# A change to a kernel

A Trainium2 kernel in Tile for eight cores. Each change is traced through the code before it is run; then its result is given, and at the end why.

## The inputs

The reference program's inputs, by name, type and shape, before any split over the cores:

~~~text
L0_attn_hidden_states: bfloat16 [4, 1024, 256]
L0_attn_queries: bfloat16 [4, 64, 256]
L0_attn_combiners: bfloat16 [4, 256, 64]
L0_ffn_W1: bfloat16 [8, 256, 1024]
L0_ffn_b1: bfloat16 [8, 1024]
L0_ffn_W2: bfloat16 [8, 1024, 256]
L0_ffn_b2: bfloat16 [8, 256]
L0_ffn_Wr: bfloat16 [256, 8]
L0_ffn_br: bfloat16 [8]
L0_c: bfloat16 [4, 256]
L0_wmod: bfloat16 [256, 1536]
L1_attn_w0: bfloat16 [256, 1024]
L1_attn_w1: bfloat16 [1024, 256]
L1_attn_w2: bfloat16 [256, 1024]
L1_ffn_router_w: bfloat16 [8, 256]
L1_ffn_expert_weights: bfloat16 [8, 256, 256]
L1_c: bfloat16 [4, 256]
L1_wmod: bfloat16 [256, 1536]
~~~

## The kernel

This version passes the check below. Parts that the changes do not touch are left out, as marked.

~~~python
import concourse.bass as bass
from concourse import mybir
from concourse.libnrt import get_dma_mask_from_physical, logical_to_physical_core_id
BF = mybir.dt.bfloat16
F32 = mybir.dt.float32
ALU = mybir.AluOpType
ACT = mybir.ActivationFunctionType
AX = mybir.AxisListType
GROUPS = [list(range(8))]
CAP = 56
def input_shard_spec():
    b = ("core_a", "core_b")
    return {
        "L0_attn_hidden_states": (b, None, None),
        "L0_c": (b, None),
        "L1_c": (b, None),
    }
def kernel(tc, ins, outs):
    nc = tc.nc
    with tc.sbuf_pool(name="flag", bufs=1) as fp:
        ok = fp.tile([128, 1], mybir.dt.int32, name="ok")
        with tc.sbuf_pool(name="cst", bufs=1) as cp, tc.sbuf_pool(name="wk", bufs=2) as wk, tc.psum_pool(
# ... lines 23 to 32 left out
def _emit(tc, nc, ins, outs, cp, wk, pp, ok):
    V, S, T, P, SY = nc.vector, nc.scalar, nc.tensor, nc.gpsimd, nc.sync
    def ct(shape, dt, name, tag=None):
        return cp.tile(shape, dt, name=name, tag=tag or name)
    def wt(shape, dt, name, bufs=2):
        return wk.tile(shape, dt, name=name, bufs=bufs)
    PS = {"w": 3, "y": 1, "acc": 2, "sm": 2}
    def ps(tag, shape, dt=F32):
        return pp.tile(shape, dt, name=f"ps_{tag}", tag=tag, bufs=PS[tag])
    def bc(ap, dims, shape):
        for d in dims:
            ap = ap.unsqueeze(d)
        return ap.to_broadcast(shape)
# ... lines 46 to 74 left out
    for e in range(8):
        w = ct([128, 2, 1024], BF, f"W1_{e}")
        SY.dma_start(w[:], ins["L0_ffn_W1"][e, :, :].rearrange("(k p) h -> p k h", p=128))
        W1.append(w)
        w = ct([128, 8, 256], BF, f"W2_{e}")
        SY.dma_start(w[:], ins["L0_ffn_W2"][e, :, :].rearrange("(f p) d -> p f d", p=128))
        W2.append(w)
    wmod[1] = ct([128, 2, 1536], BF, "wmod1", tag="wmod0")
    SY.dma_start(wmod[1][:], ins["L1_wmod"][:, :].rearrange("(k p) f -> p k f", p=128))
# ... lines 84 to 89 left out
    EW = ct([128, 2, 8, 256], BF, "EW")
# ... lines 91 to 110 left out
    def late_consts():
        P.iota(iota_i[:], pattern=[[1, 64]], base=0, channel_multiplier=0)
        P.tensor_copy(iota8[:], iota_i[:, 0:8])
        P.tensor_scalar(iotas[:], iota_i[:], 1.0, None, op0=ALU.add)
        P.memset(iotas[:, CAP:64], -1.0)
        P.affine_select(out=triu[:], in_=ones[:], compare_op=ALU.is_ge, fill=0.0, base=0, pattern=[[1, 128]], channel_multiplier=-1)
    def later_consts():
        P.tensor_scalar(nident[:], ident[:], -1.0, None, op0=ALU.mult)
        P.memset(PT[:], 1.0)
        P.memset(sel[:], 1.0)
        P.affine_select(out=sel[:], in_=sel[:], compare_op=ALU.is_equal, fill=0.0, base=0, pattern=[[-1, 8], [0, 128]], channel_multiplier=1)
# ... lines 122 to 127 left out
    PT = ct([128, 8], F32, "PT")
# ... lines 129 to 139 left out
    QT = ct([128, 2, 256], BF, "QT")
    QD = ct([128, 2, 256], BF, "QD")
# ... lines 142 to 157 left out
    def mods_mm(L, v0, tag):
        pc = ps(tag, [128, 3, 2])
        for v_ in range(3):
            for ch in range(2):
                o = (v0 + v_) * 256 + ch * 128
                for k in range(2):
                    T.matmul(pc[:, v_, ch : ch + 1], wmod[L][:, k, o : o + 128], cs[:, 2 * L + k : 2 * L + k + 1], start=k == 0, stop=k == 1)
        return pc
    def mods_col(L, v0, pc):
        c = col[L]
        V.tensor_copy(c[:, v0 : v0 + 3, :], pc[:])
        V.tensor_scalar(c[:, v0 + 1, :], c[:, v0 + 1, :], 1.0, None, op0=ALU.add)
        g = c[:, v0 + 2, :]
        sg = wt([128, 2], F32, "sg")
        ab = wt([128, 2], F32, "ab")
        V.tensor_scalar(sg[:], g, 0.0, 2.0, op0=ALU.is_ge, op1=ALU.mult)
        V.scalar_tensor_tensor(ab[:], g, -1.0, g, op0=ALU.mult, op1=ALU.max)
        V.tensor_scalar(ab[:], ab[:], 0.25, None, op0=ALU.max)
        V.scalar_tensor_tensor(g, sg[:], -1.0, ab[:], op0=ALU.add, op1=ALU.mult)
    def mods_col_pool(L, v0, pc):
        c = col[L]
        S.copy(c[:, v0 : v0 + 3, :], pc[:])
        g = c[:, v0 + 2, :]
        gp, gl, gh = (wt([128, 2], F32, f"gate{i}") for i in range(3))
        P.tensor_scalar(gh[:], g, 0.25, None, op0=ALU.max)
        P.tensor_scalar(gl[:], g, -0.25, None, op0=ALU.min)
        P.tensor_scalar(gp[:], g, 0.0, None, op0=ALU.is_ge)
        P.tensor_tensor(gh[:], gh[:], gl[:], op=ALU.subtract)
        P.tensor_tensor(gh[:], gh[:], gp[:], op=ALU.mult)
        P.tensor_tensor(g, gh[:], gl[:], op=ALU.add)
        P.tensor_scalar(c[:, v0 + 1, :], c[:, v0 + 1, :], 1.0, None, op0=ALU.add)
    def gate_diag(L, v0):
        dg = wt([128, 2, 128], F32, "dg")
        for ch in range(2):
            P.tensor_scalar(dg[:, ch, :], ident[:], col[L][:, v0 + 2, ch : ch + 1], None, op0=ALU.mult)
        return dg
    def gate_bc(dg, lhs, dst, tag):
        pg = ps(tag, [128, 256])
        T.matmul(pg[:], lhs[:], dg[:].rearrange("p a b -> p (a b)"), start=True, stop=True)
        S.copy(dst, pg[:])
    def stats(i, src):
        V.bn_stats(st[:, i, :], src)
    def lnorm1(i, eng):
        dst, src = xn[:, i, :, 0:128], x_all[:, i, :].rearrange("p (c f) -> p c f", c=2)
        if eng == "s":
            S.activation(dst, src, ACT.Identity, bias=nma[:, i : i + 1], scale=ra[:, i : i + 1])
        else:
            V.tensor_scalar(dst, src, ra[:, i : i + 1], nma[:, i : i + 1], op0=ALU.mult, op1=ALU.add)
# ... lines 206 to 288 left out
    for pr_ in range(2):
        pm = ps("w", [128, 128])
        pms.append(pm)
        sl = slice(pr_ * 128, (pr_ + 1) * 128)
        n = 0
# ... lines 294 to 302 left out
        dst = pas[i // 2][:, (i % 2) * 256 : (i % 2) * 256 + 256]
        for ch in range(2):
            T.matmul(dst[:, ch * 128 : (ch + 1) * 128], hT[:, ch, i * 128 : (i + 1) * 128], Mb[:, ch, :], start=False, stop=True, skip_group_check=True)
    def warm(n, tag, pd=None):
        pd = ps(tag, [128, 512]) if pd is None else pd
        for _ in range(n):
            T.matmul(pd[:], ident[:], x_warm, start=True, stop=True)
        return pd
    x_warm = x_all[:, 0:2, :].rearrange("p n f -> p (n f)")
    def ln_stats(srcs, key):
        st_ = wt([128, 2, 6], F32, "st" + key)
        mv_ = wt([128, 2, 2], F32, "mv" + key)
        return st_, mv_
    def ln_rs(mv_, key):
        ve_ = wt([128, 2], F32, "ve" + key)
        V.tensor_scalar(ve_[:], mv_[:, :, 1], 1e-5, None, op0=ALU.add)
        r_ = wt([128, 2], F32, "r" + key)
        P.tensor_tensor(r_[:], ve_[:], mhalf[:, 0:2], op=ALU.pow)
        return r_
    def ln_apply(srcs, mv_, r_, xdst, key):
        nm = wt([128, 2], F32, "nm" + key)
        V.scalar_tensor_tensor(nm[:], mv_[:, :, 0], -1.0, r_[:], op0=ALU.mult, op1=ALU.mult)
        V.tensor_scalar(xdst[:, 0, :], srcs[0], r_[:, 0:1], nm[:, 0:1], op0=ALU.mult, op1=ALU.add)
        S.activation(xdst[:, 1, :], srcs[1], ACT.Identity, bias=nm[:, 1:2], scale=r_[:, 1:2])
    def ln_pre(srcs, key):
        st_, mv_ = ln_stats(srcs, key)
        for i in range(2):
            V.bn_stats(st_[:, i, :], srcs[i])
        for i in range(2):
            V.bn_aggr(mv_[:, i, :], st_[:, i, :])
        return mv_, ln_rs(mv_, key)
    def tr_half(xsrc):
        pts_ = []
        for ch in range(2):
            pt = ps("sm", [128, 256], BF)
            for t in range(2):
                T.transpose(pt[:, t * 128 : (t + 1) * 128], xsrc[:, t, ch * 128 : (ch + 1) * 128], ident[:])
            pts_.append(pt)
        return pts_
    def mod_half(pt, hT_, D, s, both=False):
        V.tensor_scalar(hT_[:, 0, :], pt[0][:], D[:, 0:1], s[:, 0:1], op0=ALU.mult, op1=ALU.add)
        if both:
            V.tensor_scalar(hT_[:, 1, :], pt[1][:], D[:, 1:2], s[:, 1:2], op0=ALU.mult, op1=ALU.add)
            return
        S.activation(hT_[:, 1, :], pt[1][:], ACT.Identity, bias=s[:, 1:2], scale=D[:, 1:2])
    def top2(lg, name):
        mx = wt([128, 2, 8], F32, "mx" + name)
        ix = wt([128, 2, 8], mybir.dt.uint32, "ix" + name)
        for i in range(2):
            V.max(mx[:, i, :], lg[:, i, :])
        for i in range(2):
            V.max_index(ix[:, i, :], mx[:, i, :], lg[:, i, :])
        oh = wt([128, 2, 2, 8], F32, "oh" + name)
        V.tensor_tensor(oh[:], bc(iota8[:], [1, 1], [128, 2, 2, 8]), bc(ix[:, :, 0:2], [3], [128, 2, 2, 8]), op=ALU.is_equal)
        return mx, [oh[:, :, 0, :], oh[:, :, 1, :]]
    gb0 = gbc[0][:, 1, :]
    brb = ct([1, 8], F32, "brb")
    b1T = ct([128, 64], F32, "b1T")
    b2g = ct([8, 256], BF, "b2g")
    hidb = [ct([128, 8, 2, 64], BF, f"hid{i}") for i in range(3)]
    mxc = ct([128, 2], F32, "mxc")
    xh1 = [ct([128, 2, 256], BF, f"xn1_{h}") for h in range(2)]
    pass_src = [[pas[h][:, t * 256 : t * 256 + 256] for t in range(2)] for h in range(2)]
    moe_in = [None, None]
    pbr = ps("sm", [1, 8])
    for k in range(2):
        T.matmul(pbr[:], sbT[:, k : k + 1], wr0[:, k, :], start=k == 0, stop=False)
    T.matmul(pbr[:], ones[0:1, 0:1], br0[:], start=False, stop=True)
    pb1 = ps("w", [128, 64], BF)
    T.transpose(pb1[:], b1r[:], ident[0:64, 0:64])
    pgb = ps("y", [128, 256])
    T.matmul(pgb[:], onesf[:], dgb[:].rearrange("p a b -> p (a b)"), start=True, stop=True)
    warm(6, "w")
    lna = [ln_pre(pass_src[0], "b"), None]
    S.copy(x1[:, 0:2, :].rearrange("p n f -> p (n f)"), pas[0][:])
    lna[1] = ln_pre(pass_src[1], "b")
    V.tensor_copy(brb[:], pbr[:])
    ln_apply([x1[:, 0, :], x1[:, 1, :]], *lna[0], xh1[0], "b")
    for hb in hidb:
        P.memset(hb[:, :, :, CAP:64], 0.0)
    def prep0(h):
        xh = xh1[h]
        wtag = "sm" if h else "w"
        pt = tr_half(xh)
        xT = wt([128, 2, 256], BF, "xT", bufs=1)
        V.tensor_copy(xT[:, 0, :], pt[0][:])
        S.copy(xT[:, 1, :], pt[1][:])
        yield
        pl = ps("sm", [128, 2, 8])
        for t in range(2):
            T.matmul(pl[:, t, :], onesf[0:1, :], brb[:], start=True, stop=False)
            for k in range(2):
                T.matmul(pl[:, t, :], xT[:, k, t * 128 : (t + 1) * 128], Wrm[:, k, :], start=False, stop=k == 1)
        yield
        mx, oh = top2(pl, "0")
        mask = wt([128, 2, 8], BF, "mask")
        V.tensor_tensor(mask[:], oh[0], oh[1], op=ALU.add)
        if h:
            yield
            yield
        pcu = ps("sm", [128, 2, 8])
        T.matmul(pcu[:], triu[:], mask[:], start=True, stop=True)
        d = wt([128, 2], F32, "d")
        V.tensor_tensor(d[:], mx[:, :, 1], mx[:, :, 0], op=ALU.subtract)
        S.activation(d[:], d[:], ACT.Tanh, scale=0.5)
        yield
        cm = ct([128, 2, 8], F32, f"cm{h}")
        V.tensor_tensor(cm[:], pcu[:], mask[:], op=ALU.mult)
        Sm = ct([128, 8, 2, 64], BF, f"Sm{h}")
        for t in range(2):
            V.tensor_tensor(Sm[:, :, t, :], bc(iotas[:], [1], [128, 8, 64]), bc(cm[:, t, :], [2], [128, 8, 64]), op=ALU.is_equal)
            if h:
                yield
        xs = ct([128, 2, 8, 2, CAP], BF, f"xs{h}")
        for t in range(2):
            for ch in range(2):
                px = ps("y" if h == 0 and t == 1 and ch == 1 else wtag, [128, 8, CAP])
                T.matmul(px[:], xh[:, t, ch * 128 : (ch + 1) * 128], Sm[:, :, t, 0:CAP], start=True, stop=True)
                if ch == 0:
                    V.tensor_scalar(xs[:, ch, :, t, :], px[:], Db0[:, ch : ch + 1], sb0[:, ch : ch + 1], op0=ALU.mult, op1=ALU.add)
                else:
                    S.activation(xs[:, ch, :, t, :], px[:], ACT.Identity, bias=sb0[:, ch : ch + 1], scale=Db0[:, ch : ch + 1])
                if h:
                    yield
        moe_in[h] = [xs, None, None]
        if h == 0:
            yield
        w = wt([128, 2, 2], F32, "w12")
        V.tensor_scalar(w[:, :, 0], d[:], -0.5, 0.5, op0=ALU.mult, op1=ALU.add)
        V.tensor_scalar(w[:, :, 1], d[:], 0.5, 0.5, op0=ALU.mult, op1=ALU.add)
        ws = wt([128, 2, 8], F32, "ws")
        wst = wt([128, 2, 8], F32, "wst")
        V.tensor_tensor(ws[:], oh[0], w[:, :, 0:1].to_broadcast([128, 2, 8]), op=ALU.mult)
        V.tensor_tensor(wst[:], oh[1], w[:, :, 1:2].to_broadcast([128, 2, 8]), op=ALU.mult)
        wb = wt([128, 2, 8], BF, "wb")
        V.tensor_tensor(wb[:], ws[:], wst[:], op=ALU.add)
        yield
        Sw = wt([128, 8, 2, 64], BF, "Sw", bufs=1)
        for t in range(2):
            P.tensor_tensor(Sw[:, :, t, :], Sm[:, :, t, :], bc(wb[:, t, :], [2], [128, 8, 64]), op=ALU.mult)
        V.tensor_reduce(mxc[:, h : h + 1], cm[:], op=ALU.max, axis=AX.XY)
        yield
        pw = ps("sm", [8, 256], BF)
        for t in range(2):
            T.transpose(pw[:, t * 128 : (t + 1) * 128], wb[:, t, :], ident[:])
        wT = ct([8, 256], BF, f"wT{h}")
        V.tensor_copy(wT[:], pw[:])
        yield
        yield
        pC = ps("sm", [128, 8, 128], BF)
        C = ct([128, 8, 128], BF, f"C{h}")
        for e in range(8):
            T.transpose(pC[:, e, :], Sw[:, e].rearrange("p t s -> p (t s)"), ident[:])
        S.copy(C[:], pC[:])
        moe_in[h] = [xs, C, wT]
    x2 = ct([128, 4, 256], F32, "x2")
    cnt = [0]
    def up(h, e):
        xs = moe_in[h][0]
        hid = hidb[cnt[0] % 3]
        cnt[0] += 1
        for fg in range(2):
            pw = ps("w", [128, 4, 2, CAP])
            for f4 in range(4):
                f = fg * 4 + f4
                for k in range(2):
                    T.matmul(pw[:, f4], W1[e][:, k, f * 128 : (f + 1) * 128], xs[:, k, e], start=k == 0, stop=k == 1)
            for f4 in range(4):
                f = fg * 4 + f4
                bias = b1T[:, e * 8 + f : e * 8 + f + 1]
                if fg == 0:
                    S.activation(hid[:, f, :, 0:CAP], pw[:, f4], ACT.Relu, bias=bias)
                else:
                    V.tensor_scalar(hid[:, f, :, 0:CAP], pw[:, f4], bias, 0.0, op0=ALU.add, op1=ALU.max)
        return hid
    def down(h, e, hid):
        py = ps("y", [128, 256])
        for f in range(8):
            T.matmul(py[:], hid[:, f].rearrange("p t s -> p (t s)"), W2[e][:, f, :], start=f == 0, stop=f == 7)
        yb = wt([128, 256], BF, "yb", bufs=6)
        V.tensor_tensor(yb[:], py[:], gb0, op=ALU.mult)
        return yb
    accs = {}
    def comb(h, e, yb):
        xs, C, wT = moe_in[h]
        if e == 0:
            accs[h] = [ps("acc", [128, 256]) for _ in range(2)]
            for t in range(2):
                T.matmul(accs[h][t][:], wT[:, t * 128 : (t + 1) * 128], b2g[:], start=True, stop=False, skip_group_check=True)
        for t in range(2):
            sl = slice(t * 64, t * 64 + 64)
            T.matmul(accs[h][t][:], C[sl, e, :], yb[sl, :], start=False, stop=e == 7, skip_group_check=True)
        if e == 7:
            for t in range(2):
                V.tensor_tensor(x2[:, 2 * h + t, :], accs[h][t][:], x1[:, 2 * h + t, :], op=ALU.add)
    sa1, D1, sb1, Db1 = (col[1][:, q, :] for q in (0, 1, 3, 4))
    ga1, gb1 = gbc[1][:, 0, :], gbc[1][:, 1, :]
    aw1g = ct([128, 8, 256], BF, "aw1g", tag="x_all")
    rwT = ct([128, 2, 8], BF, "rwT")
    def setup1():
        yield
        pa_ = mods_mm(1, 0, "sm")
        pb_ = mods_mm(1, 3, "sm")
        yield
        mods_col_pool(1, 0, pa_)
        mods_col_pool(1, 3, pb_)
        d0 = gate_diag(1, 0)
        d1 = gate_diag(1, 3)
        yield
        yield
        yield
        gate_bc(d0, onesf, ga1, "sm")
        yield
        gate_bc(d1, onesf, gb1, "sm")
        yield
        prw = ps("sm", [128, 2, 8], BF)
        for k in range(2):
            T.transpose(prw[:, k, :], rw1[:, k * 128 : (k + 1) * 128], ident[0:8, 0:8])
        V.tensor_copy(rwT[:], prw[:])
    def pool_fold():
        for f in range(8):
            P.tensor_tensor(aw1g[:, f], aw1[:, f], ga1, op=ALU.mult)
            if f % 2:
                yield
        for e in range(2):
            ew_fold(e)
            yield
    def ew_fold(e):
        for k in range(2):
            P.tensor_tensor(EW[:, k, e], EW[:, k, e], gb1, op=ALU.mult)
    h3T = [ct([128, 2, 256], BF, f"h3T{h}") for h in range(2)]
    xn2 = [ct([128, 2, 256], BF, f"xn2_{h}") for h in range(2)]
    def prep1(h):
        src = [x2[:, 2 * h, :], x2[:, 2 * h + 1, :]]
        l = ln_stats(src, "c")
        for i in range(2):
            V.bn_stats(l[0][:, i, :], src[i])
            if h == 0:
                yield
        for i in range(2):
            V.bn_aggr(l[1][:, i, :], l[0][:, i, :])
        l = (l[1], ln_rs(l[1], "c"))
        yield
        ln_apply(src, *l, xn2[h], "c")
        yield
        if h == 0:
            yield
        mod_half(tr_half(xn2[h]), h3T[h], D1, sa1)
    z0, z2 = [None, None], [None, None]
    la = ct([128, 4], F32, "la")
    def zphase(h):
        z0[h] = ct([128, 8, 256], BF, f"z0_{h}", tag=f"W2_{3 * h}")
        z2[h] = ct([128, 8, 256], BF, f"z2_{h}", tag=f"W2_{3 * h + 1}")
        hd = ct([128, 8, 256], BF, f"hd_{h}", tag=f"W2_{3 * h + 2}")
        for fg in range(4):
            p0, p2 = ps("w", [128, 2, 256]), ps("w" if fg % 2 or (h == 0 and fg == 0) else "y", [128, 2, 256])
            for pz_, w in ((p0, aw0), (p2, aw2)):
                for q in range(2):
                    f = 2 * fg + q
                    for k in range(2):
                        T.matmul(pz_[:, q, :], w[:, k, f * 128 : (f + 1) * 128], h3T[h][:, k, :], start=k == 0, stop=k == 1)
            fs = slice(2 * fg, 2 * fg + 2)
            s = wt([128, 2, 256], BF, "s", bufs=2)
            S.activation(s[:], p0[:], ACT.Silu)
            V.tensor_copy(z2[h][:, fs, :], p2[:])
            V.tensor_tensor(hd[:, fs, :], s[:], z2[h][:, fs, :], op=ALU.mult)
            S.copy(z0[h][:, fs, :], p0[:])
            yield
        po = ps("acc", [128, 2, 256])
        T.matmul(po[:].rearrange("p a b -> p (a b)"), nident[:], h3T[h][:].rearrange("p a b -> p (a b)"), start=True, stop=False, skip_group_check=True)
        for fs in (range(6), range(6, 8)):
            for ch in range(2):
                for f in fs:
                    T.matmul(po[:, ch, :], aw1[:, f, ch * 128 : (ch + 1) * 128], hd[:, f, :], start=False, stop=f == 7, skip_group_check=True)
        for t in range(2):
            sq = wt([128, 2, 128], BF, "sq")
            S.activation(sq[:], po[:, :, t * 128 : (t + 1) * 128], ACT.Square, accum_out=la[:, 2 * h + t : 2 * h + t + 1])
    def run(g):
        for _ in g:
            pass
    g0 = prep0(0)
    next(g0)
    V.tensor_copy(b1T[:], pb1[:])
    S.copy(gb0, pgb[:])
    S.copy(x1[:, 2:4, :].rearrange("p n f -> p (n f)"), pas[1][:])
    warm(1, "w")
    next(g0)
    warm(4, "w")
    next(g0)
    warm(2, "w")
    next(g0)
    ln_apply([x1[:, 2, :], x1[:, 3, :]], *lna[1], xh1[1], "b")
    P.tensor_tensor(b2g[:], b2[:], gb0[0:8, :], op=ALU.mult)
    later_consts()
    g1 = prep0(1)
    bg = [g0, g1, setup1()]
    def bgstep():
        while bg:
            try:
                next(bg[0])
                return
            except StopIteration:
                bg.pop(0)
    items = [(h, e) for h in range(2) for e in range(8)]
    hid = up(*items[0])
    next(g1)
    bgstep()
    pend = []
    def flush(keep):
        while len(pend) > keep:
            comb(*pend.pop(0))
    zg = [None, None]
    for n, (h, e) in enumerate(items):
        if n + 1 < 16:
            nxt = up(*items[n + 1])
        else:
            zg[0] = zphase(0)
            next(zg[0])
            nxt = None
        bgstep()
        yb = down(h, e, hid)
        bgstep()
        if e in (0, 4):
            flush(0)
            if e == 0 and h == 1:
                bg.append(prep1(0))
                bg.append(pool_fold())
        hid = nxt
        pend.append((h, e, yb))
    flush(0)
    while bg:
        bgstep()
    bg.append(prep1(1))
    bgstep()
    P.tensor_scalar(lossw[:], onesf[:], -0.001 / 131072.0, None, op0=ALU.mult)
    for e in range(2, 8):
        ew_fold(e)
    ev = ct([128, 8, 4], F32, "ev")
    rcv = [ct([128, 8, 256], BF, f"rcv{t}", tag=f"W1_{t}") for t in range(4)]
    with tc.collective(replica_groups=GROUPS, shared_outs=[ev[:]], sems=1) as cc:
        next(zg[0])
        bgstep()
        next(zg[0])
        next(zg[0])
        while bg:
            bgstep()
        run(zg[0])
        for t in range(4):
            for q in range(2):
                P.memset(rcv[t][:, 4 * q : 4 * q + 4], 0.0)
        run(zphase(1))
        x_warm = aw1[:, 0:2, :].rearrange("p n f -> p (n f)")
        warm(6, "w")
        inc = cc.remote_dma_broadcast_einops(ev[:], la[:], remote_sem=cc.sems[0], repeat="R p f -> S p R f")
        cc.wait_inc(cc.sems[0], inc, acquire=[ev[:]])
    pl = ps("sm", [128, 32])
    T.matmul(pl[:], lossw[:], ev[:].rearrange("p r n -> p (r n)"), start=True, stop=True)
    warm(9, "w")
    ls = ct([128, 8], F32, "ls")
    V.tensor_reduce(ls[:], pl[:].rearrange("p (b c) -> p c b", b=4), op=ALU.add, axis=AX.X)
    dec = ct([128, 8], F32, "dec")
    V.tensor_scalar(dec[:], ls[:], 1.0, None, op0=ALU.add)
    V.tensor_tensor_scan(PT[:, 1:8], dec[:, 0:7], onesf[:, 0:7], 1.0, op0=ALU.mult, op1=ALU.mult)
    Po = ct([128, 4], F32, "Po")
    Po2 = ct([128, 4], F32, "Po2")
    x3 = ct([128, 4, 256], F32, "x3", tag="xn")
    h2s = {}
    def sweep_act(i):
        h, sl = i // 2, slice((i % 2) * 128, (i % 2) * 128 + 128)
        sh = ct([128, 2, 8, 128], BF, f"sh{i}", tag=f"W2_{(6, 7, 2, 5)[i]}")
        for q in range(2):
            fs = slice(4 * q, 4 * q + 4)
            S.activation(sh[:, 0, fs], z0[h][:, fs, sl], ACT.Silu, scale=PT[:, bass.ds(joff + i, 1)])
            V.tensor_tensor(sh[:, 1, fs], sh[:, 0, fs], z2[h][:, fs, sl], op=ALU.mult)
        h2s[i] = sh
    def sweep_mm(i):
        po = ps("w", [128, 256])
        for f in range(8):
            T.matmul(po[:], h2s[i][:, 1, f, :], aw1g[:, f, :], start=f == 0, stop=f == 7)
        V.scalar_tensor_tensor(x3[:, i, :], po[:], Po2[:, i : i + 1], x2[:, i, :], op0=ALU.mult, op1=ALU.add)
    ffn_in = [None, None]
    def prep2(h, mv_, r_):
        src = [x3[:, 2 * h, :], x3[:, 2 * h + 1, :]]
        xh = wt([128, 2, 256], BF, "xn3")
        if h == 0:
            ln_apply(src, mv_, r_, xh, "d")
        else:
            nm = wt([128, 2], F32, "nmd")
            V.scalar_tensor_tensor(nm[:], mv_[:, :, 0], -1.0, r_[:], op0=ALU.mult, op1=ALU.mult)
            for t in range(2):
                S.activation(xh[:, t, :], src[t], ACT.Identity, bias=nm[:, t : t + 1], scale=r_[:, t : t + 1])
        yield
        h4T = wt([128, 2, 256], BF, "h4T")
        mod_half(tr_half(xh), h4T, Db1, sb1, h == 1)
        yield
        pl = ps("w", [128, 2, 8])
        for t in range(2):
            for k in range(2):
                T.matmul(pl[:, t, :], h4T[:, k, t * 128 : (t + 1) * 128], rwT[:, k, :], start=k == 0, stop=k == 1)
        yield
        mx = wt([128, 2, 8], F32, "mx1")
        ix = wt([128, 2, 8], mybir.dt.uint32, "ix1")
        for i in range(2):
            V.max(mx[:, i, :], pl[:, i, :])
        el = wt([128, 2, 8], F32, "el")
        V.tensor_tensor(el[:], pl[:], mx[:, :, 0:1].to_broadcast([128, 2, 8]), op=ALU.subtract)
        S.activation(el[:], el[:], ACT.Exp)
        yield
        for i in range(2):
            V.max_index(ix[:, i, :], mx[:, i, :], pl[:, i, :])
        oh = wt([128, 2, 2, 8], F32, "oh1")
        V.tensor_tensor(oh[:], bc(iota8[:], [1, 1], [128, 2, 2, 8]), bc(ix[:, :, 0:2], [3], [128, 2, 2, 8]), op=ALU.is_equal)
        mask = wt([128, 2, 8], F32, "mask1")
        V.tensor_tensor(mask[:], oh[:, :, 0, :], oh[:, :, 1, :], op=ALU.add)
        yield
        es = wt([128, 2, 2], F32, "es")
        V.tensor_reduce(es[:, :, 1], el[:], op=ALU.add, axis=AX.X)
        em = wt([128, 2, 8], F32, "em")
        V.tensor_tensor(em[:], el[:], mask[:], op=ALU.mult)
        yield
        rs = wt([128, 2], F32, "rs")
        V.reciprocal(rs[:], es[:, :, 1])
        V.tensor_reduce(es[:, :, 0], em[:], op=ALU.add, axis=AX.X)
        yield
        e2 = wt([128, 2, 8], F32, "e2")
        V.tensor_tensor(e2[:], em[:], em[:], op=ALU.mult)
        dn = wt([128, 2], F32, "dn")
        V.scalar_tensor_tensor(dn[:], es[:, :, 1], 1e-6, es[:, :, 0], op0=ALU.mult, op1=ALU.add)
        bt = wt([128, 2], F32, "bt")
        V.tensor_reduce(bt[:], e2[:], op=ALU.add, axis=AX.X)
        yield
        V.reciprocal(dn[:], dn[:])
        V.tensor_tensor(bt[:], bt[:], rs[:], op=ALU.mult)
        wb = wt([128, 2, 8], BF, "wb1")
        V.tensor_tensor(wb[:], em[:], bc(dn[:], [2], [128, 2, 8]), op=ALU.mult)
        V.tensor_tensor(bt[:], bt[:], dn[:], op=ALU.mult)
        yield
        pw = ps("w" if h == 0 else "sm", [8, 256], BF)
        for t in range(2):
            T.transpose(pw[:, t * 128 : (t + 1) * 128], wb[:, t, :], ident[:])
        wT = wt([8, 256], BF, "wT1")
        if h == 0:
            V.tensor_copy(wT[:], pw[:])
        else:
            S.copy(wT[:], pw[:])
        xb = wt([128, 2, 256], F32, "xb")
        ffn_in[h] = (h4T, wT, xb)
        yield
        for t in range(2):
            P.tensor_scalar(xb[:, t, :], gb1, bt[:, t : t + 1], None, op0=ALU.mult)
            P.tensor_tensor(xb[:, t, :], xb[:, t, :], x3[:, 2 * h + t, :], op=ALU.add)
            yield
    out = outs[0]
    xws = {}
    def ffn_w(i):
        h4T, wT, xb = ffn_in[i // 2]
        ts = slice((i % 2) * 128, (i % 2) * 128 + 128)
        wbc = wt([128, 8, 128], BF, "wbc")
        xw = ct([128, 8, 2, 128], BF, f"xw{i}", tag=f"W1_{4 + i}")
        for q in range(2):
            pb = ps("y" if i == 3 and q == 1 else "w", [128, 4, 128])
            for e4 in range(4):
                T.matmul(pb[:, e4, :], sel[:, q * 4 + e4, :], wT[:, ts], start=True, stop=True)
            S.copy(wbc[:, q * 4 : q * 4 + 4], pb[:])
            if q == 0:
                yield
        yield
        xws[i] = xw
        for q in range(2):
            es = slice(q * 4, q * 4 + 4)
            for k in range(2):
                V.tensor_tensor(xw[:, es, k, :], bc(h4T[:, k, ts], [1], [128, 4, 128]), wbc[:, es], op=ALU.mult)
                yield
    pfs = {}
    def ffn_mm(i, lo=0, hi=4):
        if lo == 0:
            pfs[i] = ps("acc", [128, 256])
        pf = pfs[i]
        for blk in range(lo, hi):
            q, k = divmod(blk, 2)
            for e in range(4 * q, 4 * q + 4):
                T.matmul(pf[:], xws[i][:, e, k, :], EW[:, k, e, :], start=blk == 0 and e == 0, stop=e == 7 and k == 1)
    def ffn_o(i):
        ob = wt([128, 256], BF, "ob")
        V.tensor_tensor(ob[:], pfs[i][:], ffn_in[i // 2][2][:, i % 2, :], op=ALU.add)
        return ob
    def send(cc, i, ob):
        for arm in tc.SwitchCoreId([mybir.EngineType.Pool, mybir.EngineType.SP]):
            rk = arm.logical % 8
            base = arm.logical - rk
            tgt = logical_to_physical_core_id(base)
            cc.remote_dma(
                rcv[i][:, rk, :],
                ob[:],
                remote_sem=cc.sems[i],
                pid=tgt % 8,
                routing_id=arm.pa.rid,
                dma_engine_mask=get_dma_mask_from_physical(arm.pa.phys, tgt),
            )
            if rk == 0:
                n = sum(bin(get_dma_mask_from_physical(logical_to_physical_core_id(base + q), tgt)).count("1") for q in range(8))
                cc.wait_inc(cc.sems[i], n, acquire=[rcv[i][:]])
                o = out[:, :, :].rearrange("b (j n p) f -> n p b j f", j=2, p=128)
                SY.dma_start(o[i], rcv[i][:].rearrange("p (b j) f -> p b j f", b=4))
    la2 = ct([128, 4], F32, "la2")
    eps = ct([128, 4], F32, "eps")
    nidE = ct([128, 4, 128], BF, "nidE")
    fs_ = ct([128, 1], F32, "fs")
    ovf = ct([128, 2], F32, "ovf")
    fev = ct([128, 8], F32, "fev")
    def check_prep():
        V.reciprocal(eps[:], Po2[:])
        V.tensor_scalar(eps[:], eps[:], -1.0, None, op0=ALU.add)
        for i in range(4):
            P.tensor_scalar(nidE[:, i, :], nident[:], eps[:, i : i + 1], None, op0=ALU.mult)
        V.tensor_scalar(ovf[:], mxc[:], CAP + 0.5, 1e9, op0=ALU.is_gt, op1=ALU.mult)
    chk = {}
    def check(i, ch):
        sl = slice((i % 2) * 128, (i % 2) * 128 + 128)
        if ch == 0:
            chk[i] = ps("acc" if i == 2 else "y", [128, 2, 128])
        po = chk[i]
        T.matmul(po[:, ch, :], nident[:], h3T[i // 2][:, ch, sl], start=True, stop=False, skip_group_check=True)
        T.matmul(po[:, ch, :], nidE[:, i, :], h3T[i // 2][:, ch, sl], start=False, stop=False, skip_group_check=True)
        for f in range(8):
            T.matmul(po[:, ch, :], aw1[:, f, ch * 128 : (ch + 1) * 128], h2s[i][:, 1, f, :], start=False, stop=f == 7, skip_group_check=True)
    def check_sq(i):
        sq = wt([128, 2, 128], BF, "sq")
        S.activation(sq[:], chk[i][:], ACT.Square, scale=Po2[:, i : i + 1], accum_out=la2[:, i : i + 1])
    def flag_send(cc):
        dl = ct([128, 6], F32, "dl")
        V.tensor_tensor(dl[:, 0:4], la2[:], la[:], op=ALU.subtract)
        V.scalar_tensor_tensor(dl[:, 0:4], dl[:, 0:4], -1.0, dl[:, 0:4], op0=ALU.mult, op1=ALU.max)
        V.tensor_copy(dl[:, 4:6], ovf[:])
        V.tensor_reduce(fs_[:], dl[:], op=ALU.add, axis=AX.X)
        cc.remote_dma_broadcast_einops(fev[:].unsqueeze(2), fs_[:], remote_sem=cc.sems[4], repeat="R p f -> S p R f")
    def flag_recv(cc):
        cc.wait_inc(cc.sems[4], 16, acquire=[fev[:]])
        pk = ps("sm", [128, 8])
        T.matmul(pk[:], onesf[:], fev[:], start=True, stop=True)
        tot = ct([128, 1], F32, "tot")
        V.tensor_reduce(tot[:], pk[:], op=ALU.add, axis=AX.X)
        V.tensor_scalar(ok[:], tot[:], 2000.0, None, op0=ALU.is_le)
# ... lines 846 to 861 left out
        def step(g, n):
            for _ in range(n):
                next(g)
# ... lines 865 to 922 left out
def _emit_general(tc, nc, ins, outs, cp, wk, pp):
    V, S, T, P, SY = nc.vector, nc.scalar, nc.tensor, nc.gpsimd, nc.sync
    def ct(shape, dt, name):
        return cp.tile(shape, dt, name=name)
    def psbig(name):
        return pp.tile([128, 512], F32, name=name, tag="big", bufs=4)
    def pssm(shape, dt, name):
        return pp.tile(shape, dt, name=name, tag="sm", bufs=2)
    def psacc(name):
        return pp.tile([128, 512], F32, name=name, tag="acc", bufs=2)
# ... lines 933 to 942 left out
    for L in range(2):
        wmod.append(ct([128, 2, 1536], BF, f"wmod{L}"))
    S.dma_start(wmod[0][:], ins["L0_wmod"][:, :].rearrange("(k p) f -> p k f", p=128))
    q_sb = ct([128, 2, 256], BF, "q_sb")
# ... lines 947 to 961 left out
    for e in range(8):
        w = wk.tile([128, 2, 1024], BF, name="W1", bufs=3)
        SY.dma_start(w[:], ins["L0_ffn_W1"][e, :, :].rearrange("(k p) h -> p k h", p=128))
        W1.append(w)
        w = wk.tile([128, 8, 256], BF, name="W2", bufs=3)
        SY.dma_start(w[:], ins["L0_ffn_W2"][e, :, :].rearrange("(f p) d -> p f d", p=128))
        W2.append(w)
    SY.dma_start(wmod[1][:], ins["L1_wmod"][:, :].rearrange("(k p) f -> p k f", p=128))
    aw0 = ct([128, 2, 1024], BF, "aw0")
# ... lines 971 to 975 left out
    EW = ct([128, 2, 8, 256], BF, "EW")
# ... lines 977 to 1002 left out
    def mods(L):
# ... lines 1004 to 1018 left out
        sg = wk.tile([128, 512], F32, name="sg", bufs=1)
        ab = wk.tile([128, 512], F32, name="ab", bufs=1)
# ... lines 1021 to 1029 left out
    QT = ct([128, 2, 256], BF, "QT")
# ... lines 1031 to 1044 left out
    QD = ct([128, 2, 256], BF, "QD")
# ... lines 1046 to 1061 left out
    def ln_stats(srcs, n, name):
        st = wk.tile([128, n, 6], F32, name=f"st{name}", bufs=1)
        mv = wk.tile([128, n, 2], F32, name=f"mv{name}", bufs=1)
        for i in range(n):
            V.bn_stats(st[:, i, :], srcs(i))
            V.bn_aggr(mv[:, i, :], st[:, i, :])
        r = wk.tile([128, n], F32, name=f"r{name}", bufs=1)
        S.activation(r[:], mv[:, :, 1], ACT.Sqrt, bias=epst[:])
        V.reciprocal(r[:], r[:])
        nm = wk.tile([128, n], F32, name=f"nm{name}", bufs=1)
        V.scalar_tensor_tensor(nm[:], mv[:, :, 0], -1.0, r[:], op0=ALU.mult, op1=ALU.mult)
        return r, nm
    def normalize(dst, src, r, nm, i, eng):
        if eng == "v":
            V.tensor_scalar(dst, src, r[:, i : i + 1], nm[:, i : i + 1], op0=ALU.mult, op1=ALU.add)
        else:
            S.activation(dst, src, ACT.Identity, bias=nm[:, i : i + 1], scale=r[:, i : i + 1])
    def transpose_mod(xn, hT, scol, bcol):
        for ch in range(2):
            pt = pp.tile([128, 512], BF, name="pt", tag="sm", bufs=2)
            for i in range(4):
                T.transpose(pt[:, i * 128 : (i + 1) * 128], xn[:, i, ch * 128 : (ch + 1) * 128], ident[:])
            if ch == 0:
                V.tensor_scalar(hT[:, ch, :], pt[:], scol[:, ch : ch + 1], bcol[:, ch : ch + 1], op0=ALU.mult, op1=ALU.add)
            else:
                S.activation(hT[:, ch, :], pt[:], ACT.Identity, bias=bcol[:, ch : ch + 1], scale=scol[:, ch : ch + 1])
# ... lines 1088 to 1095 left out
    for ch in range(2):
# ... lines 1097 to 1099 left out
        for i in range(8):
            T.matmul(g[:, 128:129], xn[:, i, ch * 128 : (ch + 1) * 128], xn[:, i, 256:257], start=i == 0, stop=i == 7)
        gx.append(g)
    Gb = ct([128, 2, 128], BF, "Gb")
    sbd = ct([128, 2, 128], BF, "sbd")
# ... lines 1105 to 1145 left out
    def top2(hT_, wr_, brow, name):
        pl = pssm([128, 4, 8], F32, f"pl{name}")
        for i in range(4):
            for k in range(2):
                T.matmul(pl[:, i, :], hT_[:, k, i * 128 : (i + 1) * 128], wr_[:, k, :], start=k == 0, stop=k == 1 and brow is None)
            if brow is not None:
                T.matmul(pl[:, i, :], ones[0:1, :], brow[:], start=False, stop=True)
        lg = wk.tile([128, 4, 8], F32, name=f"lg{name}", bufs=1)
        V.tensor_copy(lg[:], pl[:])
        mx = wk.tile([128, 4, 8], F32, name=f"mx{name}", bufs=1)
        ix = wk.tile([128, 4, 8], mybir.dt.uint32, name=f"ix{name}", bufs=1)
# ... lines 1157 to 1159 left out
        ixf = wk.tile([128, 4, 2], F32, name=f"ixf{name}", bufs=1)
        V.tensor_copy(ixf[:], ix[:, :, 0:2])
        oh = []
        for k in range(2):
            o = wk.tile([128, 4, 8], F32, name=f"oh{name}{k}", bufs=1)
            V.tensor_tensor(o[:], iota8[:].unsqueeze(1).to_broadcast([128, 4, 8]), ixf[:, :, k : k + 1].to_broadcast([128, 4, 8]), op=ALU.is_equal)
            oh.append(o)
        return lg, mx, oh
    lg, mx, oh = top2(h1T, wr0, br0, "r0")
    d = wk.tile([128, 4], F32, name="d0", bufs=1)
    V.tensor_tensor(d[:], mx[:, :, 1], mx[:, :, 0], op=ALU.subtract)
    th = wk.tile([128, 4], F32, name="th", bufs=1)
    S.activation(th[:], d[:], ACT.Tanh, scale=0.5)
    w12 = wk.tile([128, 2, 4], F32, name="w12", bufs=1)
# ... lines 1174 to 1176 left out
    wt = wk.tile([128, 4, 8], F32, name="wt", bufs=1)
# ... lines 1178 to 1192 left out
    for e in range(8):
        hid = wk.tile([128, 8, 512], BF, name="hid", bufs=2)
# ... lines 1195 to 1230 left out
    PT = ct([128, 8], F32, "PT")
# ... lines 1232 to 1238 left out
    def hidden():
        for i in range(4):
            sl = slice(i * 128, (i + 1) * 128)
            s2 = wk.tile([128, 8, 128], BF, name="s2", bufs=2)
            S.activation(s2[:], z0[:, :, sl], ACT.Silu, scale=Po[:, i : i + 1])
            V.tensor_tensor(hd[:, :, sl], s2[:], z2[:, :, sl], op=ALU.mult)
# ... lines 1245 to 1247 left out
    with tc.collective(replica_groups=GROUPS, shared_outs=[e_[:] for e_ in ev], sems=7) as cc:
        for n in range(7):
            hidden()
            for ch in range(2):
# ... lines 1252 to 1254 left out
                for i in range(4):
                    sl = slice(i * 128, (i + 1) * 128)
                    df = wk.tile([128, 128], F32, name="df")
                    V.scalar_tensor_tensor(df[:], po[:, sl], Po2[:, i : i + 1], h3T[:, ch, sl], op0=ALU.mult, op1=ALU.subtract)
                    sq = wk.tile([128, 128], F32, name="sq")
# ... lines 1260 to 1265 left out
            ls = wk.tile([128, 8], F32, name="ls", bufs=1)
            V.tensor_reduce(ls[:], pl[:].rearrange("p (b c) -> p c b", b=4), op=ALU.add, axis=AX.X)
            dec = wk.tile([128, 8], F32, name="dec", bufs=1)
# ... lines 1269 to 1274 left out
    for i in range(4):
# ... lines 1276 to 1279 left out
        t = wk.tile([128, 256], F32, name="t3")
# ... lines 1281 to 1289 left out
    el = wk.tile([128, 4, 8], F32, name="el", bufs=1)
    V.tensor_tensor(el[:], mx[:], mx[:, :, 0:1].to_broadcast([128, 4, 8]), op=ALU.subtract)
    S.activation(el[:], el[:], ACT.Exp)
    es = wk.tile([128, 4], F32, name="es", bufs=1)
    V.tensor_reduce(es[:], el[:], op=ALU.add, axis=AX.X)
    V.reciprocal(es[:], es[:])
    pk = wk.tile([128, 4, 2], F32, name="pk", bufs=1)
    V.tensor_tensor(pk[:], el[:, :, 0:2], es[:].unsqueeze(2).to_broadcast([128, 4, 2]), op=ALU.mult)
    dn = wk.tile([128, 4], F32, name="dn", bufs=1)
    V.scalar_tensor_tensor(dn[:], pk[:, :, 0], 1e-6, pk[:, :, 1], op0=ALU.add, op1=ALU.add)
    V.reciprocal(dn[:], dn[:])
    wk2 = wk.tile([128, 4, 2], F32, name="wk2", bufs=1)
    V.tensor_tensor(wk2[:], pk[:], dn[:].unsqueeze(2).to_broadcast([128, 4, 2]), op=ALU.mult)
    pw_ = wk.tile([128, 4, 2], F32, name="pw_", bufs=1)
    V.tensor_tensor(pw_[:], pk[:], wk2[:], op=ALU.mult)
    bt = wk.tile([128, 4], F32, name="bt", bufs=1)
    V.tensor_tensor(bt[:], pw_[:, :, 0], pw_[:, :, 1], op=ALU.add)
    ws1 = ct([128, 4, 8], F32, "ws1")
    wt = wk.tile([128, 4, 8], F32, name="wtb", bufs=1)
# ... lines 1309 to 1314 left out
    for i in range(4):
        acc = wk.tile([128, 256], F32, name="acc")
# ... lines 1317 to 1348 left out
~~~

## The check

Each version is built for the chip and then run in the instruction-level simulator with its race detector on. The run must end, and the outputs must be finite and agree with the reference within bounds. A version can fail by a data race, a semaphore race, a deadlock, NaN or inf, wrong values, a read of memory that it has not written, or a refusal by the build. The simulator fills memory that was never written with NaN and refuses most reads of bytes that still belong to an earlier tile. Tile gives a tile its slot at its first write; tiles of one tag take their slots in the order in which the code first writes them, while other ready work may be reordered; a deadlock over slots is found when the kernel is built.

## Change 1, to the kernel above

~~~diff
--- before.py
+++ after.py
@@ -625,7 +625,7 @@
         if e in (0, 4):
             flush(0)
             if e == 0 and h == 1:
-                bg.append(prep1(0))
+                bg.insert(0, prep1(0))
                 bg.append(pool_fold())
         hid = nxt
         pend.append((h, e, yb))
~~~

### Trace

1. The diff has one hunk. In the item loop, at `e == 0 and h == 1`, `bg.append(prep1(0))` becomes `bg.insert(0, prep1(0))`, so the generator goes to the head of `bg`. No shape, semaphore or pool tag is edited. The emission order changes for what `prep1(0)` touches: `x2[:, 0:2]`, the "c" statistics tiles, `xn2[0]`, two "sm" PSUM tiles, `h3T[0]`, and the columns `D1` and `sa1`.

2. What is in `bg` at that moment? The list starts as `[g0, g1, setup1()]`. `g0` has eight yields, and four `next(g0)` calls precede the list, leaving it at yield 4, just after `moe_in[0] = [xs, None, None]`. `next(g1)` takes `g1` to yield 1, and the first `bgstep()` takes `g0` to yield 5. Trip n=0 takes `g0` to 6 and 7. In trip n=1 the first step reaches 8; the second ends `g0`, pops it and takes `g1` to yield 2.

3. `g1` (h=1) has yields as follows: xT 1, pl 2, the extra pair 3 and 4, tanh 5, Sm 6 and 7, xs 8 to 11, wb 12, reduce 13, wT 14, then 15. Trips give n=2: 3, 4; n=3: 5, 6; n=4: 7, 8; n=5: 9, 10; n=6: 11, 12; n=7: 13, 14. In n=8 the first step reaches 15, and the second finishes `g1` and runs `setup1` to its first yield. That yield is the first statement of `setup1`, so nothing of it has been emitted.

4. Does the jump starve `g1`? `comb(1, 0)` unpacks `moe_in[1]` at the flush of n=12, and needs C and wT. By step 3 `moe_in[h] = [xs, C, wT]` has already run in n=8, before the insert. `g1` is no longer in the list, so that concern ends here.

5. Is `x2` ready for `prep1(0)`? At n=8 `flush(0)` runs before the insert and combines items 4 to 7, and `comb(0, 7)` writes `x2[:, 0]` and `x2[:, 1]`. The first `bn_stats` is emitted at n=9. The source is written first.

6. After the insert, `bg` is `[prep1(0), setup1, pool_fold]`; before the change it was `[setup1, prep1(0), pool_fold]`. `prep1(0)` has five yields: one after each of two `bn_stats`, one after `ln_rs`, one after `ln_apply`, one for `h == 0`. Steps: n=9 gives 1 and 2, n=10 gives 3 and 4, n=11 gives 5. The second step of n=11 emits `mod_half(tr_half(xn2[h]), h3T[h], D1, sa1)`, the generator ends, and only then does the same `bgstep` resume `setup1`.

7. Who writes `D1` and `sa1` before that? `sa1, D1, sb1, Db1 = (col[1][:, q, :] for q in (0, 1, 3, 4))` are views of `col[1]`. The printed writers for L=1 are `mods_col_pool(1, 0, pa_)` and `mods_col_pool(1, 3, pb_)` in `setup1`: `S.copy(c[:, v0 : v0 + 3, :], pc[:])` followed by the +1 on row `v0 + 1`. The step of n=11 that ends `prep1(0)` resumes `setup1` only as far as `mods_mm`; `mods_col_pool` is emitted in n=12. Allocation of `col` is left out, but the code that computes layer 1's modulation is this one.

8. Could scheduling still put the write first? The dependencies come from the order in which the code traces accesses, so the later `S.copy` into `col[1]` is ordered after the reads by VectorE `tensor_scalar` and ScalarE `activation`. No reordering supplies the values; the read is of bytes with no writer before it. This is a fault on every schedule, and it is ordered, hence not a race.

9. Remaining places. `pool_fold` still follows `setup1`, so `ga1` and `gb1` are written by `gate_bc` before `aw1g` and EW use them. `rwT` and `sb1`, `Db1` are read only in `prep2`, long after. The "sm" tiles of `tr_half` are two, consumed by `mod_half` straight after their transposes, before `mods_mm` takes that tag; two slots suffice. `zphase(0)` reads `h3T[0]` at n=15, after n=11.

10. Weighing: the one finding is the read of `col[1]` ahead of its first write. If it were let through, NaN would follow into `h3T[0]` and everything after it, but the unwritten read comes first. Forecast: failure as a read of never-written memory, with NaN the less likely label for the same fault.

Verdict before the run: it reads memory that it has not written, or goes out of bounds (chance of passing: 4 in 100).

### Result

The version read memory that it had not written, or went out of bounds.

~~~text
concourse.bass_interp.WorkerFailure: Worker process crashed during simulation: 1 (exit code 1), 2 (exit code 1), 3 (exit code 1), 4 (exit code 1), 5 (exit code 1), 6 (exit code 1), 7 (exit code 1), 8 (exit code 1)
Worker 1 raised RuntimeError: Attempt to read data for sbuf tensor col1_215 (id: 61) accessed memory that's uninitialized
(The other workers' errors are in this exception's `raised`, and on stderr.)
~~~

## Trying a fix

Step 7 already found it: the message's `col1_215` is `col[1]`, whose columns `D1` and `sa1` `mod_half` reads in n=11; every worker, 1 to 8, failed. The repair has to emit both `mods_col_pool` calls first, so `setup1` is advanced two yields before `prep1(0)` takes the head.

~~~diff
--- before.py
+++ after.py
@@ -626,4 +626,6 @@
             flush(0)
             if e == 0 and h == 1:
+                for _ in range(2):
+                    next(bg[0])
                 bg.insert(0, prep1(0))
                 bg.append(pool_fold())
~~~

In n=8 `bg[0]` is `setup1` at its first yield, so two `next` calls emit `mods_mm`, both `mods_col_pool` calls and the `gate_diag` pair before `prep1(0)` exists. The two "sm" tiles are copied out before `tr_half` needs the slots. The "dg" tiles live longer, but two slots hold both and nothing else uses them. `gate_bc` still precedes `pool_fold`. The main remaining risk is a wrong yield count, which would stop at the same read; recounting gives the same state. Chance of passing: 92 in 100.

The patched version passed the check.

The run confirms that the patch cures the fault; the patched version was not run on a chip. `prep1(0)` keeps its steps in n=9 to n=11. Given up is the change's order for `mods_mm`, `mods_col_pool` and `gate_diag`. "both `mods_col_pool` calls" overstates the need: `mods_col_pool(1, 0, pa_)` alone writes `D1` and `sa1`. "nothing else uses them" of the "dg" slots is a guess at left-out lines, where `dgb` is made.

## Why change 1 failed

The deciding rule comes from step 8 and the message: bytes need a writer earlier in emission order than their reader, and a later write waits for the read instead of feeding it. Before the change, `bg.append(prep1(0))` protected these lines, because `bgstep` exhausts `setup1` before it starts `prep1(0)`.

On a chip (not run) the modulation would use whatever those SBUF bytes held, so `h3T[0]` and what follows would be wrong; the checker is not merely objecting.

The trace in hindsight. The forecast was right. Steps 6 and 7 decided it, and they hold: their count puts the end of `prep1(0)` one trip before `mods_col_pool`.

Step 7 noted that the allocation of `col` is left out; the result settles that no unseen line writes the bytes in question before the read. Step 10 ranked the unwritten read before NaN, which the message confirms. The patched version shows no second fault under the check.

To carry over. When a generator is moved ahead of another in a list whose head is stepped until it ends, count the yields and check that, for all the bytes it reads, a write is emitted before the step that reads them.
